# A change to a kernel

A Trainium2 kernel in raw Bass. Each change is traced through the code before it is run; then its result is given, and at the end why.

## The inputs

From the reference program:

~~~python
kernel_name = 'mk_adaln_d1_jaxref_r8_0be8da'
~~~

The reference program's inputs, by name, type and shape:

~~~text
L0_attn_x: float32 [8, 512, 128]
L0_attn_pre_norm_w: float32 [128]
L0_attn_conv_w: float32 [128, 1, 4]
L0_attn_conv_b: float32 [128]
L0_attn_w_a: float32 [128, 128]
L0_attn_w_i: float32 [128, 128]
L0_attn_w_v: float32 [128, 128]
L0_attn_out_proj_w: float32 [128, 128]
L0_attn_decay_bias: float32 [128]
L0_attn_ffn_norm_w: float32 [128]
L0_attn_w_gate_up: float32 [1024, 128]
L0_attn_w_down: float32 [128, 512]
L0_ffn_gamma: float32 [128]
L0_ffn_beta: float32 [128]
L0_ffn_Wr: float32 [128, 8]
L0_ffn_br: float32 [8]
L0_ffn_W1: float32 [8, 128, 512]
L0_ffn_b1: float32 [8, 512]
L0_ffn_W2: float32 [8, 512, 128]
L0_ffn_b2: float32 [8, 128]
L0_c: float32 [8, 128]
L0_wmod: float32 [128, 768]
~~~

## The kernel

This version passes the check below. Parts that the changes do not touch are left out, as marked.

~~~python
import math
from contextlib import ExitStack
import concourse.bass as bass
from concourse import mybir
F32 = mybir.dt.float32
BF16 = mybir.dt.bfloat16
U32 = mybir.dt.uint32
I32 = mybir.dt.int32
ALU = mybir.AluOpType
ACT = mybir.ActivationFunctionType
AX_X = mybir.AxisListType.X
P = 128
CHUNK = 64
TAPS = 4
TOP = 2
LEAD = 2
WAYS = 2
RING = 8
Y_RING = 4
LN_EPS = 1e-5
RMS_EPS = 1e-6
A_MIN = 1e-10
LOG_A_MIN = math.log(A_MIN)
OM_MIN = 1e-8
GATE_MIN = 0.25
SA, CA, GA, SB, CB, GB = range(6)
RES, TMP, SCR, CONV, AA, II, OM, LL, CD, EE = range(10)
F_RES, F_TMP, F_SILU, F_XN, F_IN, F_ACT = 0, 1, 2, 4, 5, 6
F_XNT = F_SILU
LN_AT = (0, 2, 2)
def layer_kernel(nc, x, cT, wmod, conv_w, conv_b, pre_w, w_aT, w_iT, w_vT, out_wT, decay_b, ffn_w, w_guT, w_dT,
                 gamma, beta, w_r, b_r, w1, b1_by_feature, w2, b2, ident, scan_mask, iota, partition_id, out):
    B, T, D = x.shape
    E, _, F = w1.shape
    NT = T // P
    TT = B * NT
    G = B // WAYS
    FC = F // P
    GC = w_guT.shape[1] // P // 2
    NC = T // CHUNK
    ST = -(-((TOP * TT * P + E * (P - 1)) // P) // RING) * RING
    mods_dram = nc.dram_tensor("mods_scratch", [B, 6 * D], F32, kind="Internal").ap()
    shift_dram = nc.dram_tensor("shift_scratch", [1, E * D], F32, kind="Internal").ap()
    xn_dram = nc.dram_tensor("xn_scratch", [TT * P, D], F32, kind="Internal").ap()
    y_dram = nc.dram_tensor("y_scratch", [ST * P, D], F32, kind="Internal").ap()
    with ExitStack() as ctx:
        def sb(name, shape, dt=F32):
            return ctx.enter_context(nc.sbuf_tensor(name, shape, dt))
        def sem(name):
            return ctx.enter_context(nc.semaphore(name))
        def sems(name, n):
            return [sem(f"{name}{i}") for i in range(n)]
        banks = [ctx.enter_context(nc.psum_tensor(f"bank{i}", [P, 512], F32)) for i in range(8)]
# ... lines 54 to 60 left out
        wd_sb = sb("wd_sb", [P, GC, D])
        wr_sb = sb("wr_sb", [P, E])
        gamma_row, beta_row = sb("gamma_row", [P, D]), sb("beta_row", [P, D])
        br_row = sb("br_row", [P, E])
# ... lines 65 to 74 left out
        mix_buf, ffn_buf = work[:WAYS], work[WAYS:]
# ... lines 76 to 78 left out
        mv = [sb(f"mv{p}", [P, NT, 2]) for p in range(3 * WAYS)]
        var_eps = [sb(f"var_eps{p}", [P, NT]) for p in range(3 * WAYS)]
        rstd = [sb(f"rstd{p}", [P, NT]) for p in range(3 * WAYS)]
        sumsq = [sb(f"sumsq{p}", [P, NT]) for p in range(3 * WAYS)]
        end_in = [sb(f"end_in{p}", [P, NC]) for p in range(WAYS)]
        state = [sb(f"state{p}", [P, NC + 1]) for p in range(WAYS)]
        logit = [sb(f"logit{p}", [P, NT, E]) for p in range(WAYS)]
        row_max = [sb(f"row_max{p}", [P, NT]) for p in range(WAYS)]
        row_sum = [sb(f"row_sum{p}", [P, NT]) for p in range(WAYS)]
        probs = sb("probs", [P, TT, E])
        best = sb("best", [P, TT, 8])
        best_at = sb("best_at", [P, TT, 8], U32)
        at_f = sb("at_f", [P, TOP, TT])
        count_bf = sb("count_bf", [P, TT, E], BF16)
        before = sb("before", [P, P], BF16)
        ones_bf = sb("ones_bf", [P, P], BF16)
        tile_mask = sb("tile_mask", [P, E, TT])
# ... lines 96 to 106 left out
        def flat(w, a, n, rows=P):
            return work[w][0:rows, a:a + -(-n // T), :].rearrange("p a t -> p (a t)")[:, 0:n]
# ... lines 109 to 130 left out
        x_loaded, mods_loaded, xn_stored = sems("x_loaded", WAYS), sems("mods_loaded", WAYS), sems("xn_stored", WAYS)
        cond_loaded, small_loaded, mixer_w_loaded = sem("cond_loaded"), sem("small_loaded"), sem("mixer_w_loaded")
        ffn_w_loaded, expert_w_loaded, rows_loaded = sem("ffn_w_loaded"), sem("expert_w_loaded"), sem("rows_loaded")
# ... lines 134 to 140 left out
        hr_ready, hrT_mm, hrT_copied = sem("hr_ready"), sem("hrT_mm"), sem("hrT_copied")
# ... lines 142 to 152 left out
        gate_mm, up_mm, silu_ready, act_ready = sem("gate_mm"), sem("up_mm"), sem("silu_ready"), sem("act_ready")
        down_mm, x3_ready, x3_gated, x1_ready = sem("down_mm"), sem("x3_ready"), sem("x3_gated"), sem("x1_ready")
        h2_ready, h2_gated, base_ready, xn_ready = (sem(n) for n in ("h2_ready", "h2_gated", "base_ready", "xn_ready"))
        xnT_mm, xnT_copied, router_mm = sem("xnT_mm"), sem("xnT_copied"), sem("router_mm")
        logits_ready, max_ready, shifted, exp_ready = (
            sem(n) for n in ("logits_ready", "max_ready", "shifted", "exp_ready"))
        sum_ready, inv_ready, probs_ready, best_ready, best_at_ready = (
            sem(n) for n in ("sum_ready", "inv_ready", "probs_ready", "best_ready", "best_at_ready"))
# ... lines 161 to 172 left out
        block = ctx.enter_context(nc.Block())
        def ways(g):
            return () if g is None else range(WAYS)
        def seq(g, p):
            return g * WAYS + p + 1
        def in_rounds(eng, round_of):
            round_of(0, None)
            with eng.Fori(1, G) as g:
                round_of(g, g - 1)
            round_of(None, G - 1)
        def x_of(g, p):
            return xs[:, bass.ds(g * WAYS + p, 1)].rearrange("p b n d -> p (b n) d")
        def wait_apart(eng, settled, count, s, value):
            if not isinstance(value, int):
                value = eng.to_reg(value)
            eng.wait_ge(settled, count)
            eng.wait_ge(s, value)
        def after_first(s, n):
            return not isinstance(s, int) or s >= n
        def tiles(ap):
            return ap.rearrange("p (n d) -> p n d", d=D)
        def each_tile(row, n=NT):
            return row.unsqueeze(1).to_broadcast([P, n, row.shape[-1]])
        @block.sync
# ... lines 197 to 252 left out
        def _(pe):
            pe.wait_ge(cond_act, 1)
            pe.wait_ge(cond_loaded, 32)
            for h in range(2):
                pe.matmul(banks[h][0:B, 0:3 * D], cT_sb[:], wmod_sb[:, h * 3 * D:(h + 1) * 3 * D],
                          start=True, stop=True).then_inc(mods_mm, 1)
            pe.wait_ge(small_loaded, 16 * 7)
            pe.wait_ge(mixer_w_loaded, 16 * 4)
            pe.wait_ge(mods_step, 2)
            def turn(src, bank, done):
                for n in range(NT):
                    mm = pe.transpose(banks[bank][:, n * P:(n + 1) * P], src[:, n * P:(n + 1) * P], ident_sb[:])
                mm.then_inc(done, 1)
            def gate_up(g, chunks):
                for p in ways(g):
                    for c in range(GC):
                        if p * GC + c not in chunks:
                            continue
                        pe.wait_ge(hnT_copied, seq(g, p))
                        if p or c >= 2:
                            pe.wait_ge(act_ready, (g * WAYS + p) * GC + c - 1)
                        pe.matmul(banks[4 + 2 * (c % 2)][:], wgu_sb[:, c], turned[p][:],
                                  start=True, stop=True).then_inc(gate_mm, 1)
                        pe.matmul(banks[5 + 2 * (c % 2)][:], wgu_sb[:, GC + c], turned[p][:],
                                  start=True, stop=True).then_inc(up_mm, 1)
            def round_of(a, b):
                gate_up(b, range(LEAD, WAYS * GC - 1))
                for p in ways(a):
                    pe.wait_ge(hr_ready, seq(a, p))
                    if p:
                        pe.wait_ge(hrT_copied, seq(a, p - 1))
                    turn(mix_buf[p][:, TMP], 0, hrT_mm)
                gate_up(b, range(WAYS * GC - 1, WAYS * GC))
                for p in ways(b):
                    pe.wait_ge(act_ready, (b * WAYS + WAYS - 1) * GC + GC - 1 + p)
                    for n in range(NT):
                        for c in range(GC):
                            mm = pe.matmul(banks[4 + 2 * p][:, n * P:(n + 1) * P],
                                           ffn_buf[p][:, F_ACT + c, n * P:(n + 1) * P],
                                           wd_sb[:, c], start=(c == 0), stop=(c == GC - 1))
                    mm.then_inc(down_mm, 1)
                for p in ways(a):
                    pe.wait_ge(conv_step, (a * TAPS + TAPS - 1) * WAYS + p + 1)
                    for bank, w, done, free in ((1, wa_sb, lin_a, a_ready), (2, wi_sb, lin_i, i_ready),
                                                (3, wv_sb, lin_v, iv_ready)):
                        if p:
                            pe.wait_ge(free, seq(a, p - 1))
                        pe.matmul(banks[bank][:], w[:], mix_buf[p][:, CONV], start=True, stop=True).then_inc(done, 1)
                for p in ways(a):
                    pe.wait_ge(rec_ready, seq(a, p))
                    pe.wait_ge(iv_ready, seq(a, 1))
                    for n in range(NT):
                        mm = pe.matmul(banks[3 - p][:, n * P:(n + 1) * P], mix_buf[p][:, AA, n * P:(n + 1) * P],
                                       wo_sb[:], start=True, stop=True)
                    mm.then_inc(proj_mm, 1)
                for p in ways(a):
                    pe.wait_ge(hn_ready, seq(a, p))
                    if p:
                        pe.wait_ge(hnT_copied, seq(a, p - 1))
                    turn(mix_buf[p][:, TMP], 0, hnT_mm)
                if b is None:
                    pe.wait_ge(ffn_w_loaded, 32)
                    pe.wait_ge(rows_loaded, 16 * 7)
                for p in ways(b):
                    pe.wait_ge(x3_ready, seq(b, p))
                gate_up(a, range(LEAD))
                for p in ways(b):
                    pe.wait_ge(xn_ready, seq(b, p))
                    if p:
                        pe.wait_ge(xnT_copied, seq(b, p - 1))
                    turn(ffn_buf[p][:, F_XN], 1, xnT_mm)
                for p in ways(b):
                    pe.wait_ge(xnT_copied, seq(b, p))
                    for n in range(NT):
                        mm = pe.matmul(banks[2 + p][:, n * E:(n + 1) * E], ffn_buf[p][:, F_XNT, n * P:(n + 1) * P],
                                       wr_sb[:], start=True, stop=True)
                    mm.then_inc(router_mm, 1)
            in_rounds(pe, round_of)
            pe.wait_ge(b1_relu_ready, 1)
            pe.wait_ge(expert_w_loaded, 32)
            pe.wait_ge(logits_ready, B)
            for e in range(E):
                half, at = divmod(e * D, 512)
                for c in range(FC):
                    mm = pe.matmul(banks[4 + half][0:1, at:at + D], b1_relu[:, e * FC + c:e * FC + c + 1],
                                   w2_sb[:, e, c], start=(c == 0), stop=(c == FC - 1))
            mm.then_inc(shift_mm, 1)
            pe.wait_ge(counts_ready, 1)
            pe.wait_ge(x3_ready, B)
            pe.wait_ge(xnT_copied, B)
            counts = count_bf[:].rearrange("p t e -> p (t e)")
            pe.matmul(banks[0][:, 0:TT * E], before[:], counts, start=True, stop=True)
            pe.matmul(banks[1][:, 0:TT * E], ones_bf[:], counts, start=True, stop=True).then_inc(ranks_mm, 1)
            pe.wait_ge(logits_ready, B)
            table = banks[2][:, 0:2 * ST]
            pe.matmul(table, ones_bf[:], zeros_bf[:], start=True, stop=False)
            for k in range(TOP):
                pe.wait_ge(hot_ready, k + 1)
                with pe.Fori(0, TT // 4) as t4:
                    for m in range(4):
                        pe.matmul(table, hot_slot[:, k, bass.ds(t4 * 4 + m, 1)].rearrange("p t s -> p (t s)"),
                                  token_part[:, k, bass.ds(t4 * 4 + m, 1)].rearrange("p t a s -> p (t a s)"),
                                  start=False, stop=False)
            pe.matmul(table, ones_bf[:], zeros_bf[:], start=False, stop=True).then_inc(table_full, 1)
            pe.wait_ge(experts_ready, 1)
            pe.wait_ge(shift_ready, 1)
            def turn_x(q, r):
                s = q * RING + r
                pe.wait_ge(x_gathered[r], q * 16 + 16)
                if after_first(s, 2):
                    pe.wait_ge(xT_copied, s - 1)
                pe.transpose(banks[4 + r % 2][:, 0:P], x_slots[r], ident_sb[:]).then_inc(xT_mm, 1)
            def expert(s):
                return pe.value_load(expert_of[0:1, bass.ds(s, 1)], min_val=0, max_val=E - 1)
            def first(q, r):
                s = q * RING + r
                pe.wait_ge(xT_copied, s + 1)
                pe.wait_ge(w1_placed, s + 1)
                if after_first(s, 2):
                    pe.wait_ge(hT_ready, s - 1)
                for c in range(FC):
                    mm = pe.matmul(banks[r % 2][:, c * P:(c + 1) * P], w1_now[r % 2][:, c * P:(c + 1) * P],
                                   xT_sb[r % 2], start=True, stop=True)
                mm.then_inc(hT_mm, 1)
            def second(q, r):
                s = q * RING + r
                e = expert(s)
                pe.wait_ge(hT_ready, s + 1)
                if after_first(s, 2):
                    pe.wait_ge(y_ready, s - 1)
                for c in range(FC):
                    mm = pe.matmul(banks[6 + r % 2][:, 0:D], hT_sb[r % 2][:, c * P:(c + 1) * P],
                                   w2_sb[:, bass.ds(e, 1), c].rearrange("p e d -> p (e d)"),
                                   start=(c == 0), stop=(c == FC - 1))
                mm.then_inc(y_mm, 1)
# ... lines 388 to 401 left out
        def _(act):
# ... lines 403 to 408 left out
            def mean_square(g, k, buf, src, ready):
                for p in ways(g):
                    act.wait_ge(ready, seq(g, p))
                    for n in range(NT):
                        ins = nc.scalar.activation(tiles(mix_buf[p][:, TMP])[:, n], tiles(buf[p][:, src])[:, n],
                                                   ACT.Square, scale=D ** -0.5,
                                                   accum_out=sumsq[k * WAYS + p][:, n:n + 1])
                    ins.then_inc(rms_sum[k], 1)
            def over_rms(g, k, buf, src, done):
                for p in ways(g):
                    act.wait_ge(rms_rstd[k], seq(g, p))
                    for n in range(NT):
                        ins = nc.scalar.activation(tiles(mix_buf[p][:, TMP])[:, n], tiles(buf[p][:, src])[:, n],
                                                   ACT.Copy, scale=rstd[k * WAYS + p][:, n:n + 1])
                    ins.then_inc(done, 1)
            def silu(g, chunks):
                for p in ways(g):
                    for c in range(GC):
                        if p * GC + c not in chunks:
                            continue
                        act.wait_ge(gate_mm, (g * WAYS + p) * GC + c + 1)
                        if c >= 2:
                            act.wait_ge(act_ready, (g * WAYS + p) * GC + c - 1)
                        nc.scalar.activation(ffn_buf[p][:, F_SILU + c % 2], banks[4 + 2 * (c % 2)][:],
                                             ACT.Silu).then_inc(silu_ready, 1)
            def round_of(a, b):
                silu(b, range(LEAD, LEAD + 2))
                mean_square(a, 0, mix_buf, RES, h_ready)
                silu(b, range(LEAD + 2, WAYS * GC - 2))
                over_rms(a, 0, mix_buf, RES, hr_ready)
                silu(b, range(WAYS * GC - 2, WAYS * GC - 1))
                for p in ways(a):
                    act.wait_ge(hrT_mm, seq(a, p))
                    act.wait_ge(pads_zero, 2 * WAYS)
                    nc.scalar.copy(padded[p][:, TAPS - 1:], banks[0][:]).then_inc(hrT_copied, 1)
                silu(b, range(WAYS * GC - 1, WAYS * GC))
                for p in ways(a):
                    buf = mix_buf[p]
                    act.wait_ge(lin_a, seq(a, p))
                    nc.scalar.activation(buf[:, AA], banks[1][:], ACT.Sigmoid, bias=decay_sb[:]).then_inc(a_ready, 1)
                    act.wait_ge(lin_i, seq(a, p))
                    nc.scalar.activation(buf[:, II], banks[2][:], ACT.Sigmoid).then_inc(i_ready, 1)
                    act.wait_ge(a_ready, seq(a, p))
                    nc.scalar.activation(buf[:, OM], buf[:, AA], ACT.Square).then_inc(a_sq, 1)
                for p in ways(a):
                    buf = mix_buf[p]
                    act.wait_ge(a_clip, seq(a, p))
                    nc.scalar.activation(buf[:, LL], buf[:, LL], ACT.Ln).then_inc(log_a, 1)
                    act.wait_ge(one_minus, seq(a, p))
                    nc.scalar.activation(buf[:, OM], buf[:, OM], ACT.Ln, scale=-1.0).then_inc(log_om, 1)
                for p in ways(a):
                    act.wait_ge(log_om, seq(a, p))
                    nc.scalar.activation(mix_buf[p][:, OM], mix_buf[p][:, OM], ACT.Exp, scale=0.5).then_inc(scale_in, 1)
                for p in ways(a):
                    buf = mix_buf[p]
                    act.wait_ge(log_clip, seq(a, p))
                    nc.scalar.activation(buf[:, EE], buf[:, EE], ACT.Exp, scale=-1.0).then_inc(inv_decay, 1)
                    nc.scalar.activation(buf[:, CD], buf[:, CD], ACT.Exp).then_inc(decay, 1)
                mean_square(a, 1, ffn_buf, F_IN, x2_ready)
                over_rms(a, 1, ffn_buf, F_IN, hn_ready)
                for p in ways(a):
                    act.wait_ge(hnT_mm, seq(a, p))
                    nc.scalar.activation(turned[p][:], banks[0][:], ACT.Copy, scale=ffnw_sb[:]).then_inc(hnT_copied, 1)
                for p in ways(b):
                    act.wait_ge(xnT_mm, seq(b, p))
                    nc.scalar.copy(ffn_buf[p][:, F_XNT], banks[1][:]).then_inc(xnT_copied, 1)
                for p in ways(b):
                    act.wait_ge(shifted, seq(b, p))
                    nc.scalar.activation(logit[p][:], logit[p][:], ACT.Exp).then_inc(exp_ready, 1)
                for p in ways(b):
                    act.wait_ge(router_mm, seq(b, p))
                silu(a, range(LEAD))
            in_rounds(act, round_of)
            act.wait_ge(rows_loaded, 16 * 7)
            act.wait_ge(x2_ready, B)
            nc.scalar.activation(b1_relu, b1_cols[:].rearrange("p e c -> p (e c)"), ACT.Relu).then_inc(b1_relu_ready, 1)
            def copy_x(q, r):
                act.wait_ge(xT_mm, q * RING + r + 1)
                nc.scalar.copy(xT_sb[r % 2], banks[4 + r % 2][:, 0:P]).then_inc(xT_copied, 1)
            def relu_h(q, r):
                s = q * RING + r
                e = act.value_load(expert_of[0:1, bass.ds(s, 1)], min_val=0, max_val=E - 1)
                act.wait_ge(hT_mm, s + 1)
                for c in range(FC):
                    at = slice(c * P, (c + 1) * P)
                    ins = nc.scalar.activation(hT_sb[r % 2][:, at], banks[r % 2][:, at], ACT.Relu,
                                               bias=b1_cols[:, bass.ds(e, 1), c])
                ins.then_inc(hT_ready, 1)
            act.wait_ge(experts_ready, 1)
            for s in range(RING):
                copy_x(*divmod(s, RING))
# ... lines 500 to 507 left out
        def _(dve):
# ... lines 509 to 533 left out
            def stats_of(g, k, src, ready):
                for p in ways(g):
                    at = LN_AT[k] * WAYS + p
                    wait_apart(dve, pads_zero, 2 * WAYS, *ready(p))
                    for n in range(NT):
                        ins = nc.vector.bn_stats(stats[at][:, n], src(p)[:, n])
                    ins.then_inc(ln_stats[k], 1)
                for p in ways(g):
                    at = LN_AT[k] * WAYS + p
                    wait_apart(dve, pads_zero, 2 * WAYS, ln_stats[k], seq(g, p))
                    for n in range(NT):
                        ins = nc.vector.bn_aggr(mv[at][:, n], stats[at][:, n])
                    ins.then_inc(ln_mv[k], 1)
            def centred(g, k, src, dst, row_scale):
                for p in ways(g):
                    dve.wait_ge(ln_mv[k], seq(g, p))
                    for n in range(NT):
                        ins = nc.vector.scalar_tensor_tensor(
                            out=tiles(dst(p))[:, n], in0=src(p)[:, n], scalar=mv[LN_AT[k] * WAYS + p][:, n, 0:1],
                            in1=row_scale(p), op0=ALU.subtract, op1=ALU.mult)
                    ins.then_inc(xhat[k], 1)
            def shifted_rows(g, k, dst, row_shift):
                for p in ways(g):
                    dve.wait_ge(ln_rstd[k], seq(g, p))
                    dve.wait_ge(xhat[k], seq(g, p))
                    for n in range(NT):
                        h = tiles(dst(p))[:, n]
                        ins = nc.vector.scalar_tensor_tensor(
                            out=h, in0=h, scalar=rstd[LN_AT[k] * WAYS + p][:, n:n + 1], in1=row_shift(p),
                            op0=ALU.mult, op1=ALU.add)
                    ins.then_inc((h_ready, h2_ready, xn_ready)[k], 1)
            def row(g, p, k):
                return mods[:, bass.ds(g * WAYS + p, 1), k].rearrange("p b d -> p (b d)")
            def gated(g, chunks):
                for p in ways(g):
                    for c in range(GC):
                        if p * GC + c not in chunks:
                            continue
                        dve.wait_ge(silu_ready, (g * WAYS + p) * GC + c + 1)
                        dve.wait_ge(up_mm, (g * WAYS + p) * GC + c + 1)
                        nc.vector.tensor_tensor(ffn_buf[p][:, F_ACT + c], banks[5 + 2 * (c % 2)][:],
                                                ffn_buf[p][:, F_SILU + c % 2], ALU.mult).then_inc(act_ready, 1)
            def round_of(a, b):
                def res(p):
                    return mix_buf[p][:, RES]
                def h2(p):
                    return ffn_buf[p][:, F_RES]
                def xn(p):
                    return ffn_buf[p][:, F_XN]
                gated(b, range(0, 1))
                stats_of(a, 0, lambda p: x_of(a, p), lambda p: (x_loaded[p], a * 16 + 16))
                gated(b, range(1, 2))
                for p in ways(a):
                    dve.wait_ge(mods_loaded[p], a * 16 + 16)
                centred(a, 0, lambda p: x_of(a, p), res, lambda p: row(a, p, CA))
                gated(b, range(2, 3))
                shifted_rows(a, 0, res, lambda p: row(a, p, SA))
                gated(b, range(3, WAYS * GC - 2))
                for k in range(TAPS):
                    for p in ways(a):
                        y, tap = mix_buf[p][:, CONV], taps[:, TAPS - 1 - k:TAPS - k]
                        h = padded[p][:, TAPS - 1 - k:TAPS - 1 - k + T]
                        if k == 0:
                            dve.wait_ge(hrT_copied, seq(a, p))
                            ins = nc.vector.tensor_scalar(y, h, tap, convb_sb[:], ALU.mult, ALU.add)
                        else:
                            dve.wait_ge(conv_step, (a * TAPS + k - 1) * WAYS + p + 1)
                            ins = nc.vector.scalar_tensor_tensor(out=y, in0=h, scalar=tap, in1=y, op0=ALU.mult,
                                                                 op1=ALU.add)
                        ins.then_inc(conv_step, 1)
                    if k < 2:
                        gated(b, range(WAYS * GC - 2 + k, WAYS * GC - 1 + k))
                for p in ways(b):
                    dve.wait_ge(down_mm, seq(b, p))
                    nc.vector.tensor_tensor(h2(p), banks[4 + 2 * p][:], ffn_buf[p][:, F_IN],
                                            ALU.add).then_inc(x3_ready, 1)
                for p in ways(a):
                    buf = mix_buf[p]
                    dve.wait_ge(a_ready, seq(a, p))
                    nc.vector.tensor_scalar(buf[:, LL], buf[:, AA], A_MIN, None, ALU.max).then_inc(a_clip, 1)
                    dve.wait_ge(a_sq, seq(a, p))
                    nc.vector.tensor_scalar(buf[:, OM], buf[:, OM], -1.0, -OM_MIN, ALU.add,
                                            ALU.min).then_inc(one_minus, 1)
                    dve.wait_ge(i_ready, seq(a, p))
                    dve.wait_ge(lin_v, seq(a, p))
                    nc.vector.tensor_tensor(buf[:, II], buf[:, II], banks[3][:], ALU.mult).then_inc(iv_ready, 1)
                for p in ways(a):
                    dve.wait_ge(log_a, seq(a, p))
                    nc.vector.tensor_tensor_scan(mix_buf[p][:, CD], mask_sb[:], mix_buf[p][:, LL], 0.0, ALU.mult,
                                                 ALU.add).then_inc(log_decay, 1)
                for p in ways(a):
                    dve.wait_ge(log_decay, seq(a, p))
                    nc.vector.tensor_scalar(mix_buf[p][:, EE], mix_buf[p][:, CD], LOG_A_MIN, None,
                                            ALU.max).then_inc(log_clip, 1)
                stats_of(b, 1, lambda p: x_of(b, p), lambda p: (x1_ready, seq(b, p)))
                for p in ways(a):
                    dve.wait_ge(inv_decay, seq(a, p))
                    dve.wait_ge(u_ready, seq(a, p))
                    nc.vector.tensor_tensor(mix_buf[p][:, EE], mix_buf[p][:, EE], mix_buf[p][:, II],
                                            ALU.mult).then_inc(w_ready, 1)
                for p in ways(a):
                    dve.wait_ge(w_ready, seq(a, p))
                    nc.vector.tensor_tensor_scan(mix_buf[p][:, LL], mask_sb[:], mix_buf[p][:, EE], 0.0, ALU.mult,
                                                 ALU.add).then_inc(csum_ready, 1)
                for p in ways(a):
                    dve.wait_ge(csum_ready, seq(a, p))
                    dve.wait_ge(decay, seq(a, p))
                    nc.vector.tensor_tensor(end_in[p][:], mix_buf[p][:, CD, CHUNK - 1::CHUNK],
                                            mix_buf[p][:, LL, CHUNK - 1::CHUNK], ALU.mult).then_inc(ends_ready, 1)
                for p in ways(a):
                    dve.wait_ge(ends_ready, seq(a, p))
                    nc.vector.tensor_tensor_scan(state[p][:, 1:], mix_buf[p][:, CD, CHUNK - 1::CHUNK], end_in[p][:],
                                                 0.0, ALU.mult, ALU.add).then_inc(state_ready, 1)
                for p in ways(a):
                    dve.wait_ge(state_ready, seq(a, p))
# ... lines 649 to 651 left out
                                            ALU.add).then_inc(with_state, 1)
                centred(b, 1, lambda p: x_of(b, p), h2, lambda p: row(b, p, CB))
                shifted_rows(b, 1, h2, lambda p: row(b, p, SB))
                for p in ways(a):
                    dve.wait_ge(proj_mm, seq(a, p))
                    nc.vector.tensor_tensor(ffn_buf[p][:, F_IN], banks[3 - p][:], res(p), ALU.add).then_inc(x2_ready, 1)
                stats_of(b, 2, lambda p: tiles(h2(p)), lambda p: (h2_ready, seq(b, p)))
                if b is not None:
                    dve.wait_ge(rows_loaded, 16 * 7)
                centred(b, 2, lambda p: tiles(h2(p)), xn, lambda p: gamma_row[:])
                shifted_rows(b, 2, xn, lambda p: beta_row[:])
                for p in ways(b):
                    dve.wait_ge(router_mm, seq(b, p))
                    nc.vector.tensor_tensor(logit[p][:], banks[2 + p][:, 0:NT * E].rearrange("p (n e) -> p n e", e=E),
                                            each_tile(br_row[:]), ALU.add).then_inc(logits_ready, 1)
                for p in ways(b):
                    dve.wait_ge(logits_ready, seq(b, p))
                    nc.vector.tensor_reduce(row_max[p][:], logit[p][:], AX_X, ALU.max).then_inc(max_ready, 1)
                for p in ways(b):
                    dve.wait_ge(max_ready, seq(b, p))
                    nc.vector.tensor_tensor(logit[p][:], logit[p][:],
                                            row_max[p][:].unsqueeze(2).to_broadcast([P, NT, E]),
                                            ALU.subtract).then_inc(shifted, 1)
                for p in ways(b):
                    dve.wait_ge(exp_ready, seq(b, p))
                    nc.vector.tensor_reduce(row_sum[p][:], logit[p][:], AX_X, ALU.add).then_inc(sum_ready, 1)
                for p in ways(b):
                    dve.wait_ge(sum_ready, seq(b, p))
                    nc.vector.reciprocal(row_sum[p][:], row_sum[p][:]).then_inc(inv_ready, 1)
                for p in ways(b):
                    dve.wait_ge(xn_stored[p], b * 16 + 16)
                    dve.wait_ge(h2_gated, seq(b, p))
                    dve.wait_ge(inv_ready, seq(b, p))
                    nc.vector.tensor_tensor(probs[:, bass.ds((b * WAYS + p) * NT, NT)], logit[p][:],
                                            row_sum[p][:].unsqueeze(2).to_broadcast([P, NT, E]),
                                            ALU.mult).then_inc(probs_ready, 1)
            in_rounds(dve, round_of)
            dve.wait_ge(probs_ready, B)
            for t in range(TT):
                ins = nc.vector.max(best[:, t], probs[:, t])
            ins.then_inc(best_ready, 1)
            dve.wait_ge(best_ready, 1)
            for t in range(TT):
                ins = nc.vector.max_index(best_at[:, t], best[:, t], probs[:, t])
# ... lines 696 to 698 left out
            def link(ins):
                steps[0] += 1
                ins.then_inc(dve_step, 1)
                dve.wait_ge(dve_step, steps[0])
            dve.wait_ge(base_ready, B)
            for p in range(WAYS):
                dve.wait_ge(xn_stored[p], 16 * G)
            for k in range(TOP):
                link(nc.vector.tensor_copy(at_f[:, k], best_at[:, :, k]))
# ... lines 708 to 767 left out
            def expert(s):
                return dve.value_load(expert_of[0:1, bass.ds(s, 1)], min_val=0, max_val=E - 1)
            def place_w1(q, r):
                s = q * RING + r
                e = expert(s)
                if after_first(s, 2):
                    dve.wait_ge(hT_mm, s - 1)
                nc.vector.tensor_copy(w1_now[r % 2],
                                      w1_sb[:, bass.ds(e, 1)].rearrange("p e f -> p (e f)")).then_inc(w1_placed, 1)
            def add_shift(q, r):
                s = q * RING + r
                e = expert(s)
                dve.wait_ge(y_mm, s + 1)
                if after_first(s, Y_RING):
                    dve.wait_ge(y_stored[r % Y_RING], (q * (RING // Y_RING) + r // Y_RING) * 16)
                nc.vector.tensor_tensor(y_sb[r % Y_RING], banks[6 + r % 2][:, 0:D],
                                        shift_rows[:, bass.ds(e, 1)].rearrange("p e d -> p (e d)"),
                                        ALU.add).then_inc(y_ready, 1)
# ... lines 786 to 823 left out
        def _(pool):
            pool.wait_ge(consts_set, 1)
            def inverse_root(g, part, src, eps, start, mid, done):
                for p in ways(g):
                    at = part * WAYS + p
                    pool.wait_ge(start, seq(g, p))
                    nc.gpsimd.tensor_tensor(var_eps[at][:], src[at], eps[:], ALU.add).then_inc(mid, 1)
                for p in ways(g):
                    at = part * WAYS + p
                    pool.wait_ge(mid, seq(g, p))
                    nc.gpsimd.tensor_tensor(rstd[at][:], var_eps[at][:], neg_half[:], ALU.pow).then_inc(done, 1)
            def layer_norm(g, k):
                inverse_root(g, LN_AT[k], [m[:, :, 1] for m in mv], ln_eps, ln_mv[k], ln_var[k], ln_rstd[k])
            def rms_norm(g, k):
                inverse_root(g, k, [m[:] for m in sumsq], rms_eps, rms_sum[k], rms_var[k], rms_rstd[k])
            def row(g, p, k):
                return mods[:, bass.ds(g * WAYS + p, 1), k].to_broadcast([P, NT, D])
            def round_of(a, b):
                layer_norm(a, 0)
                rms_norm(a, 0)
                for p in ways(b):
                    pool.wait_ge(x3_ready, seq(b, p))
                    h = tiles(ffn_buf[p][:, F_RES])
                    nc.gpsimd.tensor_tensor(h, h, row(b, p, GA), ALU.mult).then_inc(x3_gated, 1)
                for p in ways(b):
                    wait_apart(pool, consts_set, 1, x3_gated, seq(b, p))
                    nc.gpsimd.tensor_tensor(x_of(b, p), x_of(b, p), tiles(ffn_buf[p][:, F_RES]),
                                            ALU.add).then_inc(x1_ready, 1)
                for p in ways(a):
                    pool.wait_ge(scale_in, seq(a, p))
                    pool.wait_ge(iv_ready, seq(a, p))
                    nc.gpsimd.tensor_tensor(mix_buf[p][:, II], mix_buf[p][:, II], mix_buf[p][:, OM],
                                            ALU.mult).then_inc(u_ready, 1)
                layer_norm(b, 1)
                for p in ways(a):
                    pool.wait_ge(with_state, seq(a, p))
                    pool.wait_ge(decay, seq(a, p))
                    nc.gpsimd.tensor_tensor(mix_buf[p][:, AA], mix_buf[p][:, LL], mix_buf[p][:, CD],
                                            ALU.mult).then_inc(rec_ready, 1)
                rms_norm(a, 1)
                layer_norm(b, 2)
                for p in ways(b):
                    pool.wait_ge(h2_ready, seq(b, p))
                    nc.gpsimd.tensor_tensor(tiles(ffn_buf[p][:, F_TMP]), tiles(ffn_buf[p][:, F_RES]), row(b, p, GB),
                                            ALU.mult).then_inc(h2_gated, 1)
                for p in ways(b):
                    wait_apart(pool, consts_set, 1, h2_gated, seq(b, p))
                    nc.gpsimd.tensor_tensor(x_of(b, p), x_of(b, p), tiles(ffn_buf[p][:, F_TMP]),
                                            ALU.add).then_inc(base_ready, 1)
# ... lines 873 to 875 left out
            for p in range(WAYS):
                pool.wait_ge(xn_stored[p], 16 * G)
            def gather_x(q):
                for h in range(2):
                    at = gather_at[:, h, 0:half]
                    if after_first(q, 1):
                        for r in range(half):
                            pool.wait_ge(x_gathered[h * half + r], q * 16)
                        pool.wait_ge(xT_mm, (q - 1) * RING + (h + 1) * half)
                    nc.gpsimd.tensor_copy(at, token_of[:, bass.ds(q * RING + h * half, half)]).then_inc(gather_at_ready, 1)
                    wait_apart(pool, tokens_ready, 1, gather_at_ready, q * 2 + h + 1)
                    for r in range(half):
# ... lines 888 to 912 left out
def kernel(**inputs):
# ... lines 914 to 916 left out
    def a(name):
        return _np.asarray(inputs["L0_" + name])
    def rows(v, n):
        return v.reshape(n, -1)
    w1, w2, b1 = a("ffn_W1"), a("ffn_W2"), a("ffn_b1")
    E, D, F = w1.shape
    T = a("attn_x").shape[1]
# ... lines 924 to 953 left out
    for name, v in arrays.items():
        v = _np.ascontiguousarray(v)
        given[f"in_{name}"] = v
        aps[name] = nc.dram_tensor(f"in_{name}", v.shape, mybir.dt.from_np(v.dtype), kind="ExternalInput").ap()
    shape = a("attn_x").shape
    aps["out"] = nc.dram_tensor("out_0", shape, F32, kind="ExternalOutput").ap()
# ... lines 960 to 963 left out
~~~

## The check

Each version is built for the chip and then run in the instruction-level simulator with its race detector on. The run must end, and the outputs must be finite and agree with the reference within bounds. A version can fail by a data race, a semaphore race, a deadlock, NaN or inf, wrong values, a read of memory that it has not written, or a refusal by the build. The simulator fills memory that was never written with NaN and refuses most reads of bytes that still belong to an earlier tile.

## Change 1, to the kernel above

~~~diff
--- before.py
+++ after.py
@@ -26,7 +26,6 @@
 SA, CA, GA, SB, CB, GB = range(6)
 RES, TMP, SCR, CONV, AA, II, OM, LL, CD, EE = range(10)
 F_RES, F_TMP, F_SILU, F_XN, F_IN, F_ACT = 0, 1, 2, 4, 5, 6
-F_XNT = F_SILU
 LN_AT = (0, 2, 2)
 def layer_kernel(nc, x, cT, wmod, conv_w, conv_b, pre_w, w_aT, w_iT, w_vT, out_wT, decay_b, ffn_w, w_guT, w_dT,
                  gamma, beta, w_r, b_r, w1, b1_by_feature, w2, b2, ident, scan_mask, iota, partition_id, out):
@@ -82,10 +81,8 @@
         sumsq = [sb(f"sumsq{p}", [P, NT]) for p in range(3 * WAYS)]
         end_in = [sb(f"end_in{p}", [P, NC]) for p in range(WAYS)]
         state = [sb(f"state{p}", [P, NC + 1]) for p in range(WAYS)]
-        logit = [sb(f"logit{p}", [P, NT, E]) for p in range(WAYS)]
-        row_max = [sb(f"row_max{p}", [P, NT]) for p in range(WAYS)]
-        row_sum = [sb(f"row_sum{p}", [P, NT]) for p in range(WAYS)]
         probs = sb("probs", [P, TT, E])
+        row_max, row_sum = sb("row_max", [P, TT]), sb("row_sum", [P, TT])
         best = sb("best", [P, TT, 8])
         best_at = sb("best_at", [P, TT, 8], U32)
         at_f = sb("at_f", [P, TOP, TT])
@@ -176,10 +173,12 @@
         def seq(g, p):
             return g * WAYS + p + 1
         def in_rounds(eng, round_of):
-            round_of(0, None)
-            with eng.Fori(1, G) as g:
-                round_of(g, g - 1)
-            round_of(None, G - 1)
+            round_of(0, None, None)
+            round_of(1, 0, None)
+            with eng.Fori(2, G) as g:
+                round_of(g, g - 1, g - 2)
+            round_of(None, G - 1, G - 2)
+            round_of(None, None, G - 1)
         def x_of(g, p):
             return xs[:, bass.ds(g * WAYS + p, 1)].rearrange("p b n d -> p (b n) d")
         def wait_apart(eng, settled, count, s, value):
@@ -275,29 +274,48 @@
                                   start=True, stop=True).then_inc(gate_mm, 1)
                         pe.matmul(banks[5 + 2 * (c % 2)][:], wgu_sb[:, GC + c], turned[p][:],
                                   start=True, stop=True).then_inc(up_mm, 1)
-            def round_of(a, b):
-                gate_up(b, range(LEAD, WAYS * GC - 1))
-                for p in ways(a):
-                    pe.wait_ge(hr_ready, seq(a, p))
-                    if p:
-                        pe.wait_ge(hrT_copied, seq(a, p - 1))
-                    turn(mix_buf[p][:, TMP], 0, hrT_mm)
-                gate_up(b, range(WAYS * GC - 1, WAYS * GC))
-                for p in ways(b):
-                    pe.wait_ge(act_ready, (b * WAYS + WAYS - 1) * GC + GC - 1 + p)
+            def down(g, p):
+                if g is not None:
+                    pe.wait_ge(act_ready, (g * WAYS + WAYS - 1) * GC + GC - 1 + p)
                     for n in range(NT):
                         for c in range(GC):
                             mm = pe.matmul(banks[4 + 2 * p][:, n * P:(n + 1) * P],
                                            ffn_buf[p][:, F_ACT + c, n * P:(n + 1) * P],
                                            wd_sb[:, c], start=(c == 0), stop=(c == GC - 1))
                     mm.then_inc(down_mm, 1)
+            def round_of(a, b, c):
+                gate_up(b, range(LEAD, WAYS * GC - 2))
+                for p in ways(a):
+                    pe.wait_ge(hr_ready, seq(a, p))
+                    if p:
+                        pe.wait_ge(hrT_copied, seq(a, p - 1))
+                    turn(mix_buf[p][:, TMP], 0, hrT_mm)
+                gate_up(b, range(WAYS * GC - 2, WAYS * GC))
+                for p in ways(c):
+                    pe.wait_ge(xn_ready, seq(c, p))
+                    if p:
+                        pe.wait_ge(xnT_copied, seq(c, p - 1))
+                    elif a is not None:
+                        pe.wait_ge(hrT_copied, seq(a, WAYS - 1))
+                    turn(ffn_buf[p][:, F_XN], 0, xnT_mm)
+                down(b, 0)
+                for p in ways(c):
+                    pe.wait_ge(xnT_copied, seq(c, p))
+                    for n in range(NT):
+                        at = (p * NT + n) * E
+                        mm = pe.matmul(banks[1][:, at:at + E], ffn_buf[p][:, F_TMP, n * P:(n + 1) * P], wr_sb[:],
+                                       start=True, stop=True)
+                    mm.then_inc(router_mm, 1)
                 for p in ways(a):
                     pe.wait_ge(conv_step, (a * TAPS + TAPS - 1) * WAYS + p + 1)
+                    if c is not None and not p:
+                        pe.wait_ge(logits_ready, c + 1)
                     for bank, w, done, free in ((1, wa_sb, lin_a, a_ready), (2, wi_sb, lin_i, i_ready),
                                                 (3, wv_sb, lin_v, iv_ready)):
                         if p:
                             pe.wait_ge(free, seq(a, p - 1))
                         pe.matmul(banks[bank][:], w[:], mix_buf[p][:, CONV], start=True, stop=True).then_inc(done, 1)
+                down(b, 1)
                 for p in ways(a):
                     pe.wait_ge(rec_ready, seq(a, p))
                     pe.wait_ge(iv_ready, seq(a, 1))
@@ -316,21 +334,10 @@
                 for p in ways(b):
                     pe.wait_ge(x3_ready, seq(b, p))
                 gate_up(a, range(LEAD))
-                for p in ways(b):
-                    pe.wait_ge(xn_ready, seq(b, p))
-                    if p:
-                        pe.wait_ge(xnT_copied, seq(b, p - 1))
-                    turn(ffn_buf[p][:, F_XN], 1, xnT_mm)
-                for p in ways(b):
-                    pe.wait_ge(xnT_copied, seq(b, p))
-                    for n in range(NT):
-                        mm = pe.matmul(banks[2 + p][:, n * E:(n + 1) * E], ffn_buf[p][:, F_XNT, n * P:(n + 1) * P],
-                                       wr_sb[:], start=True, stop=True)
-                    mm.then_inc(router_mm, 1)
             in_rounds(pe, round_of)
             pe.wait_ge(b1_relu_ready, 1)
             pe.wait_ge(expert_w_loaded, 32)
-            pe.wait_ge(logits_ready, B)
+            pe.wait_ge(logits_ready, G)
             for e in range(E):
                 half, at = divmod(e * D, 512)
                 for c in range(FC):
@@ -343,7 +350,7 @@
             counts = count_bf[:].rearrange("p t e -> p (t e)")
             pe.matmul(banks[0][:, 0:TT * E], before[:], counts, start=True, stop=True)
             pe.matmul(banks[1][:, 0:TT * E], ones_bf[:], counts, start=True, stop=True).then_inc(ranks_mm, 1)
-            pe.wait_ge(logits_ready, B)
+            pe.wait_ge(logits_ready, G)
             table = banks[2][:, 0:2 * ST]
             pe.matmul(table, ones_bf[:], zeros_bf[:], start=True, stop=False)
             for k in range(TOP):
@@ -431,7 +438,7 @@
                             act.wait_ge(act_ready, (g * WAYS + p) * GC + c - 1)
                         nc.scalar.activation(ffn_buf[p][:, F_SILU + c % 2], banks[4 + 2 * (c % 2)][:],
                                              ACT.Silu).then_inc(silu_ready, 1)
-            def round_of(a, b):
+            def round_of(a, b, c):
                 silu(b, range(LEAD, LEAD + 2))
                 mean_square(a, 0, mix_buf, RES, h_ready)
                 silu(b, range(LEAD + 2, WAYS * GC - 2))
@@ -442,6 +449,9 @@
                     act.wait_ge(pads_zero, 2 * WAYS)
                     nc.scalar.copy(padded[p][:, TAPS - 1:], banks[0][:]).then_inc(hrT_copied, 1)
                 silu(b, range(WAYS * GC - 1, WAYS * GC))
+                for p in ways(c):
+                    act.wait_ge(xnT_mm, seq(c, p))
+                    nc.scalar.copy(ffn_buf[p][:, F_TMP], banks[0][:]).then_inc(xnT_copied, 1)
                 for p in ways(a):
                     buf = mix_buf[p]
                     act.wait_ge(lin_a, seq(a, p))
@@ -469,16 +479,10 @@
                 for p in ways(a):
                     act.wait_ge(hnT_mm, seq(a, p))
                     nc.scalar.activation(turned[p][:], banks[0][:], ACT.Copy, scale=ffnw_sb[:]).then_inc(hnT_copied, 1)
-                for p in ways(b):
-                    act.wait_ge(xnT_mm, seq(b, p))
-                    nc.scalar.copy(ffn_buf[p][:, F_XNT], banks[1][:]).then_inc(xnT_copied, 1)
-                for p in ways(b):
-                    act.wait_ge(shifted, seq(b, p))
-                    nc.scalar.activation(logit[p][:], logit[p][:], ACT.Exp).then_inc(exp_ready, 1)
-                for p in ways(b):
-                    act.wait_ge(router_mm, seq(b, p))
                 silu(a, range(LEAD))
             in_rounds(act, round_of)
+            act.wait_ge(shifted, 1)
+            nc.scalar.activation(probs[:], probs[:], ACT.Exp).then_inc(exp_ready, 1)
             act.wait_ge(rows_loaded, 16 * 7)
             act.wait_ge(x2_ready, B)
             nc.scalar.activation(b1_relu, b1_cols[:].rearrange("p e c -> p (e c)"), ACT.Relu).then_inc(b1_relu_ready, 1)
@@ -573,7 +577,14 @@
                         dve.wait_ge(up_mm, (g * WAYS + p) * GC + c + 1)
                         nc.vector.tensor_tensor(ffn_buf[p][:, F_ACT + c], banks[5 + 2 * (c % 2)][:],
                                                 ffn_buf[p][:, F_SILU + c % 2], ALU.mult).then_inc(act_ready, 1)
-            def round_of(a, b):
+            def feed_out(g, p, before_g):
+                if g is not None:
+                    dve.wait_ge(down_mm, seq(g, p))
+                    if before_g is not None:
+                        dve.wait_ge(h2_gated, seq(before_g, p))
+                    nc.vector.tensor_tensor(ffn_buf[p][:, F_RES], banks[4 + 2 * p][:], ffn_buf[p][:, F_IN],
+                                            ALU.add).then_inc(x3_ready, 1)
+            def round_of(a, b, c):
                 def res(p):
                     return mix_buf[p][:, RES]
                 def h2(p):
@@ -588,7 +599,14 @@
                 centred(a, 0, lambda p: x_of(a, p), res, lambda p: row(a, p, CA))
                 gated(b, range(2, 3))
                 shifted_rows(a, 0, res, lambda p: row(a, p, SA))
-                gated(b, range(3, WAYS * GC - 2))
+                gated(b, range(3, 4))
+                stats_of(c, 2, lambda p: tiles(h2(p)), lambda p: (h2_ready, seq(c, p)))
+                gated(b, range(4, 5))
+                if c is not None:
+                    dve.wait_ge(rows_loaded, 16 * 7)
+                centred(c, 2, lambda p: tiles(h2(p)), xn, lambda p: gamma_row[:])
+                gated(b, range(5, 6))
+                shifted_rows(c, 2, xn, lambda p: beta_row[:])
                 for k in range(TAPS):
                     for p in ways(a):
                         y, tap = mix_buf[p][:, CONV], taps[:, TAPS - 1 - k:TAPS - k]
@@ -603,10 +621,13 @@
                         ins.then_inc(conv_step, 1)
                     if k < 2:
                         gated(b, range(WAYS * GC - 2 + k, WAYS * GC - 1 + k))
-                for p in ways(b):
-                    dve.wait_ge(down_mm, seq(b, p))
-                    nc.vector.tensor_tensor(h2(p), banks[4 + 2 * p][:], ffn_buf[p][:, F_IN],
-                                            ALU.add).then_inc(x3_ready, 1)
+                if c is not None:
+                    dve.wait_ge(router_mm, seq(c, WAYS - 1))
+                    nc.vector.tensor_tensor(
+                        probs[:, bass.ds(c * (WAYS * NT), WAYS * NT)],
+                        banks[1][:, 0:WAYS * NT * E].rearrange("p (n e) -> p n e", e=E),
+                        br_row[:].unsqueeze(1).to_broadcast([P, WAYS * NT, E]), ALU.add).then_inc(logits_ready, 1)
+                feed_out(b, 0, c)
                 for p in ways(a):
                     buf = mix_buf[p]
                     dve.wait_ge(a_ready, seq(a, p))
@@ -617,6 +638,7 @@
                     dve.wait_ge(i_ready, seq(a, p))
                     dve.wait_ge(lin_v, seq(a, p))
                     nc.vector.tensor_tensor(buf[:, II], buf[:, II], banks[3][:], ALU.mult).then_inc(iv_ready, 1)
+                feed_out(b, 1, c)
                 for p in ways(a):
                     dve.wait_ge(log_a, seq(a, p))
                     nc.vector.tensor_tensor_scan(mix_buf[p][:, CD], mask_sb[:], mix_buf[p][:, LL], 0.0, ALU.mult,
@@ -655,38 +677,22 @@
                 for p in ways(a):
                     dve.wait_ge(proj_mm, seq(a, p))
                     nc.vector.tensor_tensor(ffn_buf[p][:, F_IN], banks[3 - p][:], res(p), ALU.add).then_inc(x2_ready, 1)
-                stats_of(b, 2, lambda p: tiles(h2(p)), lambda p: (h2_ready, seq(b, p)))
-                if b is not None:
-                    dve.wait_ge(rows_loaded, 16 * 7)
-                centred(b, 2, lambda p: tiles(h2(p)), xn, lambda p: gamma_row[:])
-                shifted_rows(b, 2, xn, lambda p: beta_row[:])
-                for p in ways(b):
-                    dve.wait_ge(router_mm, seq(b, p))
-                    nc.vector.tensor_tensor(logit[p][:], banks[2 + p][:, 0:NT * E].rearrange("p (n e) -> p n e", e=E),
-                                            each_tile(br_row[:]), ALU.add).then_inc(logits_ready, 1)
-                for p in ways(b):
-                    dve.wait_ge(logits_ready, seq(b, p))
-                    nc.vector.tensor_reduce(row_max[p][:], logit[p][:], AX_X, ALU.max).then_inc(max_ready, 1)
-                for p in ways(b):
-                    dve.wait_ge(max_ready, seq(b, p))
-                    nc.vector.tensor_tensor(logit[p][:], logit[p][:],
-                                            row_max[p][:].unsqueeze(2).to_broadcast([P, NT, E]),
-                                            ALU.subtract).then_inc(shifted, 1)
-                for p in ways(b):
-                    dve.wait_ge(exp_ready, seq(b, p))
-                    nc.vector.tensor_reduce(row_sum[p][:], logit[p][:], AX_X, ALU.add).then_inc(sum_ready, 1)
-                for p in ways(b):
-                    dve.wait_ge(sum_ready, seq(b, p))
-                    nc.vector.reciprocal(row_sum[p][:], row_sum[p][:]).then_inc(inv_ready, 1)
-                for p in ways(b):
-                    dve.wait_ge(xn_stored[p], b * 16 + 16)
-                    dve.wait_ge(h2_gated, seq(b, p))
-                    dve.wait_ge(inv_ready, seq(b, p))
-                    nc.vector.tensor_tensor(probs[:, bass.ds((b * WAYS + p) * NT, NT)], logit[p][:],
-                                            row_sum[p][:].unsqueeze(2).to_broadcast([P, NT, E]),
-                                            ALU.mult).then_inc(probs_ready, 1)
+                for p in ways(c):
+                    dve.wait_ge(xn_stored[p], c * 16 + 16)
             in_rounds(dve, round_of)
-            dve.wait_ge(probs_ready, B)
+            dve.wait_ge(logits_ready, G)
+            nc.vector.tensor_reduce(row_max[:], probs[:], AX_X, ALU.max).then_inc(max_ready, 1)
+            dve.wait_ge(max_ready, 1)
+            nc.vector.tensor_tensor(probs[:], probs[:], row_max[:].unsqueeze(2).to_broadcast([P, TT, E]),
+                                    ALU.subtract).then_inc(shifted, 1)
+            dve.wait_ge(exp_ready, 1)
+            nc.vector.tensor_reduce(row_sum[:], probs[:], AX_X, ALU.add).then_inc(sum_ready, 1)
+            dve.wait_ge(sum_ready, 1)
+            nc.vector.reciprocal(row_sum[:], row_sum[:]).then_inc(inv_ready, 1)
+            dve.wait_ge(inv_ready, 1)
+            nc.vector.tensor_tensor(probs[:], probs[:], row_sum[:].unsqueeze(2).to_broadcast([P, TT, E]),
+                                    ALU.mult).then_inc(probs_ready, 1)
+            dve.wait_ge(probs_ready, 1)
             for t in range(TT):
                 ins = nc.vector.max(best[:, t], probs[:, t])
             ins.then_inc(best_ready, 1)
@@ -838,9 +844,10 @@
                 inverse_root(g, k, [m[:] for m in sumsq], rms_eps, rms_sum[k], rms_var[k], rms_rstd[k])
             def row(g, p, k):
                 return mods[:, bass.ds(g * WAYS + p, 1), k].to_broadcast([P, NT, D])
-            def round_of(a, b):
+            def round_of(a, b, c):
                 layer_norm(a, 0)
                 rms_norm(a, 0)
+                layer_norm(c, 2)
                 for p in ways(b):
                     pool.wait_ge(x3_ready, seq(b, p))
                     h = tiles(ffn_buf[p][:, F_RES])
@@ -861,7 +868,6 @@
                     nc.gpsimd.tensor_tensor(mix_buf[p][:, AA], mix_buf[p][:, LL], mix_buf[p][:, CD],
                                             ALU.mult).then_inc(rec_ready, 1)
                 rms_norm(a, 1)
-                layer_norm(b, 2)
                 for p in ways(b):
                     pool.wait_ge(h2_ready, seq(b, p))
                     nc.gpsimd.tensor_tensor(tiles(ffn_buf[p][:, F_TMP]), tiles(ffn_buf[p][:, F_RES]), row(b, p, GB),
~~~

### Trace

1. Hunks in the diff's order.
 - Constants: `F_XNT` (work slot 2) is removed.
 - Buffers: `logit`, per-way `row_max` and `row_sum` go; whole-batch `row_max`, `row_sum` of [P, TT] come.
 - `in_rounds`: two arguments become three (a, b, c), with rounds (0,None,None), (1,0,None), a loop from 2, (None,G-1,G-2), (None,None,G-1).
 - PE: `down(g, p)` is split out. `gate_up(b, ...)` is now cut at `WAYS * GC - 2`. The xn transposes move to bank 0 and the router matmuls to bank 1, both for group c. The `logits_ready` waits drop from B to G.
 - ACT: the xnT copy for c goes to `F_TMP` from bank 0. The in-round Exp goes and one Exp over `probs` comes after the rounds. The wait on `router_mm` goes.
 - DVE: `feed_out` is split per way with an `h2_gated` wait. Norm 2 moves to c inside the gated chunks. The logits go into `probs`. The softmax comes after the rounds.
 - Pool: `layer_norm(c, 2)` moves to after `rms_norm(a, 0)`.

2. The size of GC. `F_ACT` = 6 and `EE` = 9, so the buffers have ten visible slots (0 to 9), and F_ACT + c with c < GC gives GC = 4 if the slots are just filled. DVE now runs `range(3, 4)`, `range(4, 5)`, `range(5, 6)`, then 6 and 7 through `WAYS * GC - 2 + k`. With GC = 4 this covers chunks 0 to 7 once each, as the old `range(3, WAYS * GC - 2)` did.

3. Callers of `in_rounds`. PE, ACT, DVE and Pool all have a three-argument `round_of`. Whether the left-out sync block calls `in_rounds` is not shown; nothing is concluded from it.

4. Round (0, None, None). `gate_up(None, ...)` does nothing. PE transposes hr for p = 0 and 1, with `hrT_copied` waits of 1 for p = 1. ACT's `silu(None, ...)` is empty, so its copies follow `over_rms` directly. Later `gate_up(a, range(LEAD))` issues chunks 0 and 1 of group 0, so `gate_mm` ends at 2. ACT ends the round with `silu(a, range(LEAD))`, waiting on `gate_mm` 1 and 2. The gated chunks are left for round 1. Round 0 passes through these queues.

5. Round (1, 0, None), PE in order. `gate_up(b, range(LEAD, WAYS * GC - 2))` with b = 0 is chunks 2, 3, 4, 5. `gate_mm` goes from 2 to 6. Their waits are `act_ready` >= (0 * 2 + p) * 4 + c - 1: chunk 2 waits 1, chunk 3 waits 2, chunk 4 (p = 1, c = 0) waits 3, chunk 5 waits 4. DVE gives these through gated 0, 1, 2, 3.
 Then comes the hr part: p = 0 waits `hr_ready` >= seq(1, 0) = 3 and transposes into bank 0. p = 1 waits `hr_ready` >= 4 and `pe.wait_ge(hrT_copied, seq(a, p - 1))`, that is >= 3. Only after this does `gate_up(b, range(WAYS * GC - 2, WAYS * GC))` issue chunks 6 and 7.

6. Round (1, 0, None), ACT in order. `silu(b, range(LEAD, LEAD + 2))` is chunks 2 and 3, with `gate_mm` >= 3 and 4. Then `mean_square(a, 0, ...)`. `silu(b, range(LEAD + 2, WAYS * GC - 2))` is chunks 4 and 5, with `gate_mm` >= 5 and 6. `over_rms(a, 0, ...)` gives `hr_ready` 3 and 4. The next line is unchanged: `silu(b, range(WAYS * GC - 2, WAYS * GC - 1))`, chunk 6 (p = 1, c = 2). It waits `gate_mm` >= (0 + 1) * 4 + 2 + 1 = 7. Only after it come `act.wait_ge(hrT_mm, seq(a, p))` and the copy that increments `hrT_copied`.

7. Question: can ACT's wait for 7 be met before PE's wait for `hrT_copied` 3? `gate_mm` is incremented only in PE's `gate_up`. The count is 6 when PE enters the hr part, and the seventh increment belongs to chunk 6, which follows the p = 1 transpose on PE's stream. `hrT_copied` is incremented only by ACT's copy; it stands at 2 after round 0, and its third increment follows the silu of chunk 6 on ACT's stream. PE is stopped at `hrT_copied` >= 3 and ACT at `gate_mm` >= 7, each holding the other's increment behind it. A wait holds its engine's stream, and PE's only pull-ahead, by the Trainium skill's page "TensorE: Matmul & The Clock Gate", is of weight loads: matmuls stay in program order. The cycle is closed.

8. Does the unchanged ACT line really stand between the hunks? The hunk at old line 431 ends with `silu(b, range(LEAD + 2, ...))` at old 437, and the next starts at old 442 with `act.wait_ge(pads_zero, ...)`. Both are offset by 7, so the four lines 438 to 441 are as printed: `over_rms`, the chunk 6 silu, the loop head, the `hrT_mm` wait. The order holds. In the kernel before the change, PE issued chunks 2 to 6 ahead of hr, since the range ended at `WAYS * GC - 1`, and `gate_mm` reached 7 in time.

9. Does this depend on GC = 4? For any GC that leaves chunk WAYS * GC - 2 at or above LEAD, ACT takes that chunk before its hr copy, and PE issues it after the p = 1 wait. The cycle stays. It needs only a and b both present, which round (1, 0, None) gives statically.

10. The other places, briefly. `F_TMP`: Pool reads it in the `base_ready` op for c. ACT's overwrite follows `xnT_mm`, which follows `xn_ready`, `ln_rstd[2]` and Pool's `layer_norm(c, 2)`, issued after that op. The GPSIMD page has each core take its instructions in turn, on its own partitions, so the later op's completion covers the earlier one.
 `F_RES`: `feed_out` overwrites it after `dve.wait_ge(h2_gated, seq(before_g, p))`.
 Bank 1: PE waits `logits_ready` >= c + 1 before lin_a reuses it; DVE adds one per group, so the final count is G, which matches the new waits.
 Bank 0: p = 0 of xnT waits `hrT_copied` for way 1 of a. The hn transposes come later, after `rec_ready`, a chain through ACT's gates, which follow its xnT copies.
 `probs` is written for every group before the reduce, which waits `logits_ready` G. ACT's Exp waits `shifted` 1, and `exp_ready` follows it. No second fault is established.

11. Weighing. The PE and ACT cycle in round (1, 0, None) needs no particular timing and comes before any group c work. No operand among the new ones stands out as illegal: the [P, TT] reduces and broadcasts are SBUF, and the logits add has one PSUM input. The forecast is a hang in the second round, with PE held on `hrT_copied` and ACT held on `gate_mm`.

Verdict before the run: it deadlocks (chance of passing: 2 in 100).

### Result

The version deadlocked.

~~~text
DeadlockException: Deadlock detected!
simulate(): machine quiescent with 17 timeline(s) still parked — deadlock:
  Core 0: ACT waits for PE, PE waits for ACT.
  The program has branches, so an instruction said to be still to come may never run.
  Core 0: ACT is stuck at I-1898 (EventSemaphore, just before kernel.py:439): gate_mm (Sem174) is 6 and must be >= 7. PE I-349 (Matmult, kernel.py:273) would add 1, but comes 5 instructions after I-343, where PE is stuck; 17 more instructions would add to it.
  Core 0: PE is stuck at I-343 (Matmult, kernel.py:263): hrT_copied (Sem144
~~~

## Trying a fix

Step 7 found it: ACT I-1898 needs `gate_mm` 7 and sees 6; PE I-349, its next increment, follows I-343, stuck on `hrT_copied`, where the message is cut. ACT must take chunk 6's silu after both hr copies, which keeps the change's PE order.

~~~diff
--- before.py
+++ after.py
@@ -444,10 +444,9 @@
                 silu(b, range(LEAD + 2, WAYS * GC - 2))
                 over_rms(a, 0, mix_buf, RES, hr_ready)
-                silu(b, range(WAYS * GC - 2, WAYS * GC - 1))
                 for p in ways(a):
                     act.wait_ge(hrT_mm, seq(a, p))
                     act.wait_ge(pads_zero, 2 * WAYS)
                     nc.scalar.copy(padded[p][:, TAPS - 1:], banks[0][:]).then_inc(hrT_copied, 1)
-                silu(b, range(WAYS * GC - 1, WAYS * GC))
+                silu(b, range(WAYS * GC - 2, WAYS * GC))
                 for p in ways(c):
                     act.wait_ge(xnT_mm, seq(c, p))
~~~

ACT now needs only `gate_mm` 6 before its hr copies, which PE supplies before the transposes, so `hrT_copied` reaches 3 and PE goes on to chunks 6 and 7. Each silu chunk still runs once and in order, and DVE takes chunk 6 only after its first conv tap. The remaining risk is a fault in the group c work that the hang hid, such as the reuse of `F_TMP` or the left-out sync block. A pass is likelier than not. Chance of passing: 78 in 100.

The patched version passed the check.

The run confirms that the order ends, with outputs accepted and the group c lines unchanged; it was not run on a chip. The patch cures the fault and keeps the change's PE order. It gives up chunk 6's silu ahead of the hr copies on ACT. "ACT must take chunk 6's silu after both hr copies" asks too much: the way 0 copy alone brings `hrT_copied` to 3, so the silu could also stand between the two copies.

## Why change 1 failed

The rule comes from the code and the message: a wait holds its stream, so an increment placed behind it cannot release it. In the passing kernel PE's first `gate_up` range ended at `WAYS * GC - 1`, so chunk 6 preceded the hr transposes and ACT's early silu was safe.

A chip would likely hang too (not run): the waits are instructions of the program, and the Trainium skill's page "Debugging Trainium Hangs" names an unsatisfiable set of semaphore waits as a usual cause.

The trace in hindsight. The forecast was right. Step 7 decided it, on the counts from steps 5 and 6. Step 2 took GC = 4 as a guess from the slot numbers ("if the slots are just filled"); the message settles it, since chunk WAYS * GC - 2 needs a count of 2 * GC - 1 = 7. Step 3 left the sync block open, as its lines are not printed. Step 10 found no second fault; the failing run stops before any group c work, so it tests none of those points. The patched version, with those lines unchanged, passed.

To carry over. When work on one engine is split around a handshake, list, for each wait of both engines, the increments that it needs and the waits that stand before them in the other's stream; here, with one chunk moved past the hr transposes on PE, the matching `silu` had to move past at least the way 0 hr copy on ACT.
